# A change to a kernel

A Trainium2 kernel in raw Bass. Each change is traced through the code before it is run; then its result is given, and at the end why.

## The inputs

From the reference program:

~~~python
kernel_name = 'mk_flamingo_gated_d2_seqx_r4_995c9c'
~~~

The reference program's inputs, by name, type and shape:

~~~text
x: float32 [8, 256, 512]
ctx_2048: float32 [8, 256, 512]
g_xattn: float32 [2]
g_ffn: float32 [2]
L0_xattn_ssm_kernel: float32 [32, 512]
L0_xattn_D: float32 [32]
L0_ffn_w1: float32 [2048, 512]
L0_ffn_b1: float32 [2048]
L0_ffn_w2: float32 [512, 2048]
L0_ffn_b2: float32 [512]
L1_xattn_theta_w: float32 [128, 256]
L1_xattn_theta_b: float32 [128]
L1_xattn_phi_w: float32 [128, 256]
L1_xattn_phi_b: float32 [128]
L1_xattn_g_w: float32 [128, 256]
L1_xattn_g_b: float32 [128]
L1_xattn_ln_gamma: float32 [128, 512]
L1_xattn_ln_beta: float32 [128, 512]
L1_xattn_out_w: float32 [256, 128]
L1_xattn_out_b: float32 [256]
L1_ffn_w1: float32 [2048, 512]
L1_ffn_g1: float32 [512]
L1_ffn_w2: float32 [2048, 512]
L1_ffn_g2: float32 [512]
L1_ffn_w3: float32 [512, 2048]
L1_ffn_g3: float32 [2048]
~~~

## The kernel

This version passes the check below. Parts that the changes do not touch are left out, as marked.

~~~python
from contextlib import ExitStack, contextmanager
import concourse.bass as bass
from concourse import mybir
F32 = mybir.dt.float32
BF16 = mybir.dt.bfloat16
I16 = mybir.dt.int16
ALU = mybir.AluOpType
ACT = mybir.ActivationFunctionType
AX = mybir.AxisListType.X
RED = bass.bass_isa.ReduceOp
ds = bass.ds
P = 128
# ... lines 13 to 20 left out
    def done(self, ins):
        ins.then_inc(self.sem, 1)
        self.k += 1
    def wait(self):
        self.eng.wait_ge(self.sem, self.base + self.k)
    @contextmanager
    def loop(self, times, per):
        outer, before = self.base, self.k
# ... lines 29 to 33 left out
def flamingo_gated_block(nc, x_d, ctx_d, g_xattn_d, g_ffn_d, ssm_d, D_d, fw1_d, fb1_d, fw2_d, fb2_d,
                         theta_w_d, theta_b_d, phi_w_d, phi_b_d, g_w_d, g_b_d, gamma_d, beta_d,
                         out_w_d, out_b_d, bw1_d, bg1_d, bw2_d, bg2_d, bw3_d, bg3_d, out_d):
    NB, DM, L = x_d.shape
    HEADS = ssm_d.shape[0]
    HD = DM // HEADS
    FF = fw1_d.shape[0]
# ... lines 41 to 43 left out
    FT = FF // P
# ... lines 45 to 49 left out
    PAIRS = HD * 4 + HD // 2
# ... lines 51 to 56 left out
    with ExitStack() as ctx:
# ... lines 58 to 63 left out
        def cut(kib, words, dt=F32):
            a = arena[:, int(kib * KB):int(kib * KB) + words]
            return a if dt == F32 else a.bitcast(dt)
        turn = sb("turn", [P, 16 * KB])
        x_res = cut(0, NT * L).rearrange("p (t l) -> p t l", t=NT)
        ctxT = cut(32, ROWS * DM).rearrange("p (r c) -> p r c", r=ROWS)
        xn1 = cut(32, NT * L).rearrange("p (t l) -> p t l", t=NT)
        qT = cut(64, ROWS * DM).rearrange("p (r c) -> p r c", r=ROWS)
        ctx_nat = cut(96, NT * L).rearrange("p (t l) -> p t l", t=NT)
        raw = [cut(160, 2048), cut(168, 2048), cut(112, 2048), cut(120, 2048)]
        kv = cut(96, 2 * LB * NB * PAIRS).rearrange("p (s b n) -> p s b n", s=2, b=LB)
        at = 96 + 2 * LB * NB * PAIRS * 4 / 1024
        cdup = cut(at, 2 * ROWS * 12).rearrange("p (s r i) -> p s r i", s=2, r=ROWS)
        at += 2 * ROWS * 12 * 4 / 1024
        qdup = cut(at, 2 * ROWS * 16).rearrange("p (s r i) -> p s r i", s=2, r=ROWS)
        at += 2 * ROWS * 16 * 4 / 1024
        assert at <= 130
        hid = cut(0, NG * FT * L).rearrange("p (q f n) -> p q f n", q=NG, f=FT)
        order2 = [(q + 2) % NG for q in range(NG)]
        gated = cut(96, P)
        junk1 = cut(98, G * L).rearrange("p (j l) -> p j l", j=G)
        tmp1 = cut(98, NT * L * 3 // 8).rearrange("p (j l) -> p j l", l=L)
        xqT = cut(128, 4096, BF16).rearrange("p (k n) -> p k n", k=LB)
        fw1T = cut(144, 4096, BF16).rearrange("p (k f) -> p k f", k=LB)
        fw2T = cut(160, 4096, BF16).rearrange("p (f o) -> p f o", f=FT)
        hq = cut(128, 8192, BF16).rearrange("p (s f n) -> p s f n", s=2, f=FT)
        ctx3 = cut(32, NT * L).rearrange("p (t l) -> p t l", t=NT)
# ... lines 91 to 96 stand in the diff
        gx = cut(80, 2 * L).rearrange("p (s b l) -> p s b l", s=2, b=4)
        prob = cut(84, 2 * 4 * L).rearrange("p (s b t) -> p s b t", s=2, b=4)
        probT = cut(100, 4 * L).rearrange("p (b t) -> p b t", b=4)
        hln = [cut(108, L), cut(110, L), cut(160, L)]
        sil = cut(32, 4 * L).rearrange("p (c n) -> p c n", c=4)
        junk = cut(40, 2048)
        xg = cut(48, 2 * L).rearrange("p (j n) -> p j n", j=2)
        xq4T = cut(52, 2 * 512, BF16).rearrange("p (s k n) -> p s k n", s=2, k=8)
        qi4 = turn[:, 3072:3584].bitcast(I16)
        qb4 = turn[:, 3584:4096].bitcast(BF16)
        hh = cut(64, 2 * 2048).rearrange("p (s n) -> p s n", s=2)
        hg = cut(80, 2 * 2048).rearrange("p (s n) -> p s n", s=2)
        hqi = cut(96, 1024, I16)
        hqb = cut(100, 1024, BF16)
        hqT = cut(104, 1024, BF16).rearrange("p (f n) -> p f n", f=FT)
        g12 = cut(164, 2 * L).rearrange("p (j n) -> p j n", j=2)
        g3 = cut(168, 2048)
        wqi = turn[:, 0:2048].bitcast(I16).rearrange("p (s n) -> p s n", s=2)
        wqb = turn[:, 2048:4096].bitcast(BF16).rearrange("p (s n) -> p s n", s=2)
        x0 = turn[:, 0:4 * L].rearrange("p (s l) -> p s l", s=4)
        toep = cut(130, 4 * L).rearrange("p (s l) -> p s l", s=4)
        prod, half = [[m.rearrange("p (r n) -> p r n", r=ROWS) for m in (turn[:, a:a + ROWS * 32], turn[:, a + 1024:a + 1024 + ROWS * 32])]
                      for a in (0, 2048)]
        w2i = turn[:, 2048:3072].bitcast(I16)
        w2b = turn[:, 3072:4096].bitcast(BF16)
        hqi2 = turn[:, 0:2048].bitcast(I16).rearrange("p (s n) -> p s n", s=2)
# ... lines 123 to 138 left out
        sw2 = sb("sw2", [P, LB])
        iw2 = sb("iw2", [P, LB])
        sw2b = sb("sw2b", [P, L])
        diag = sw2b.rearrange("p (c n) -> p c n", c=LB)
        b2b = sb("b2b", [P, L])
        bn2 = sb("bn2", [P, 2, G, 6])
        mv2 = sb("mv2", [P, 2, G, 2])
        ve = sb("ve", [P, G])
        rstd2 = sb("rstd2", [P, 2, G])
        bn, mv, rstd = bn2[:, 0], mv2[:, 0], rstd2[:, 0]
        nmean = sb("nmean", [P, G])
        shift2 = sb("shift2", [P, 2, G])
        neg1 = sb("neg1", [P, G])
        row_sum = sb("row_sum", [P, G])
        neg_mean = sb("neg_mean", [P, G])
        sq_sum = sb("sq_sum", [P, G])
        amax = sb("amax", [P, NT])
        am1 = sb("am1", [P, 2])
        amg = sb("amg", [P, 2])
        sx = sb("sx", [P, 2])
        isx = sb("isx", [P, 2])
        s1 = sb("s1", [P, FT])
        hmax = sb("hmax", [P, NT + G - 1])
        late = sb("late", [P, 2048])
        wT3 = late[:, 0:8 * P].rearrange("p (n k) -> p n k", n=8)
        gamma = late[:, 1024:1536]
        beta = late[:, 1536:2048]
        raw2 = [late[:, :], turn[:, 0:2048]]
        tint = late[:, 0:1024].bitcast(I16).rearrange("p (s n) -> p s n", s=4)
        tbf = late[:, 0:1024].bitcast(BF16).rearrange("p (s n) -> p s n", s=4)
        traw = [cut(138, L), cut(140, L), cut(142, L), late[:, 1024:1536]]
        w3raw = cut(100, 8 * P).rearrange("p (n k) -> p n k", n=8)
        cols3 = sb("cols3", [P, 4])
        gbb = sb("gbb", [P, LAT])
        asum = sb("asum", [P, 3, FT])
        scol = sb("scol", [P, 3])
        stot = sb("stot", [P, 3])
        smean = sb("smean", [P, 3])
        inv_s = sb("inv_s", [P, 3])
        ath = sb("ath", [P, 3])
        sm = sb("sm", [P, 12])
        nmx = sb("nmx", [P, 4])
        rsum = sb("rsum", [P, 4])
        rrec = sb("rrec", [P, 4])
        q4 = sb("q4", [P, 36])
        ps = ctx.enter_context(nc.psum_tensor("ps", [P, 8, 512], F32))
        def bank_bf(b, n=1):
            return ps[:, b:b + n, :].rearrange("p b n -> p (b n)").bitcast(BF16)
        kpad_d = nc.dram_tensor("kpad_d", [HEADS, KLEN], F32, kind="Internal").ap()
        tern_d = nc.dram_tensor("tern_d", [3, FF * L], BF16, kind="Internal").ap()
        x1_d = nc.dram_tensor("x1_d", [P, NT, L], F32, kind="Internal").ap()
        names = """consts_set ident_zeroed small_in gate_in k_in kz d_added k_stored
        w2_scaled w2_used w2b_ready w2T_made w2T_out w_used sw_ready wqb_ready wT_made wT_out xn1_ready
        c_rev c_tr c_out q_tr q_out st0 rs0 xn0_ready
# ... lines 193 to 199 stand in the diff
        st4 r4_ready qs_ready qi_ready qb_ready xT_tr xT_out upa_done upb_done
        sil_done h_done sq_done r5_ready hg_done qs3_ready hqi3_ready hqb_ready hT_tr hT_out dn_done fin_done
        stored dve_steps pool_steps act_steps tanh_done swd_ready swb_made swb_out""".split()
        S = {n: sem(n) for n in names}
        x1_back = [sem(f"x1_back{g}") for g in range(NG)]
        w_in = [sem(f"w_in{s}") for s in range(4)]
        w2_in = [sem(f"w2_in{s}") for s in range(2)]
        traw_in = [sem(f"traw_in{s}") for s in range(4)]
        tint_out = [sem(f"tint_out{s}") for s in range(4)]
        toep_in = [sem(f"toep_in{s}") for s in range(2)]
        x_in = [sem(f"x_in{g}") for g in range(NG)]
        c_in = [sem(f"c_in{g}") for g in range(NG)]
        block = ctx.enter_context(nc.Block())
        def bcast_rows(ap, n):
            return bass.AP(ap.tensor, ap.offset, [[0, P], [1, n]])
        order1 = [t for half in range(TB) for t in range(half, NT, TB)]
        pool_adds = [n for n in range(G, NT) if n % 2 == 1]
        def x1_made(eng, n):
            if n in pool_adds:
                eng.wait_ge(S["x1_pool"], pool_adds.index(n) + 1)
            else:
                eng.wait_ge(S["x1_out"], n + 1)
        def w1T_place(c):
            return fw1T[:, :, c * L:(c + 1) * L], bank_bf(2 * c, 2).rearrange("p (k n) -> p k n", k=LB)
        def w2T_place(c):
            return fw2T[:, :, c * P:(c + 1) * P], bank_bf(4 + 2 * (c % 2), 2).rearrange("p (f o) -> p f o", f=FT)
        @block.sync
        def _(sp):
            for g in range(NG):
                sp.dma_start(x_res[:, G * g:G * g + G, :], x_rows[:, G * g:G * g + G, :]).then_inc(x_in[g], 16)
                sp.dma_start(ctx_nat[:, G * g:G * g + G, :], ctx_rows[:, G * g:G * g + G, :]).then_inc(c_in[g], 16)
                if g == 0:
                    sp.dma_start(kpad[:, NPAD:KLEN], ssm_d).then_inc(S["k_in"], 16)
                    sp.dma_start(dcol[:, :], D_d.rearrange("(h o) -> h o", o=1)).then_inc(S["k_in"], 16)
                    sp.dma_start(gates[:, 0:2], bcast_rows(g_xattn_d, 2)).then_inc(S["gate_in"], 16)
                    sp.dma_start(gates[:, 2:4], bcast_rows(g_ffn_d, 2)).then_inc(S["gate_in"], 16)
            sp.wait_ge(S["d_added"], 1)
            sp.dma_start(kpad_d, kpad[:, :]).then_inc(S["k_stored"], 16)
            sp.dma_start(b1[:, :], fb1_d.rearrange("(f p) -> p f", p=P), allow_slow_non_contiguous=True).then_inc(S["small_in"], 16)
            sp.dma_start(b2b[:, :], bcast_rows(fb2_d, L)).then_inc(S["small_in"], 16)
            w1c = fw1_d.rearrange("(c j p) k -> c p j k", j=4, p=P)
            w2c = fw2_d.rearrange("(c p) f -> c p f", p=P)
            for c in range(4):
                if c >= 2:
                    sp.wait_ge(S["c_rev"], G * (c + 1))
                sp.dma_start(raw[c].rearrange("p (j k) -> p j k", j=4), w1c[c]).then_inc(w_in[c], 16)
            tsrc = [bw1_d.rearrange("(r s p) k -> r s p k", s=4, p=P), bw2_d.rearrange("(r s p) k -> r s p k", s=4, p=P),
                    bw3_d.rearrange("(r p) (s k) -> r s p k", p=P, s=4)]
            tdst = [tern_d[w].rearrange("(r s p k) -> r s p k", s=4, p=P, k=L) for w in range(2)]
            tdst.append(tern_d[2].rearrange("(r p s k) -> r s p k", p=P, s=4, k=L))
            def tern_load(w, r, c):
                sp.dma_start(traw[c], tsrc[w][ds(r, 1), c].rearrange("a p k -> (a p) k")).then_inc(traw_in[c], 16)
            def tern_step(second, w, r, more):
                for c in range(4):
                    n = 3 * FT * second + FT * w + 4 * r + c
                    sp.wait_ge(S["tern_used"], n + 1)
                    if more:
                        tern_load(w if not isinstance(r, int) else (w + 1) % 3, r + 1 if not isinstance(r, int) else 0, c)
                    if second:
                        sp.dma_start(tdst[w][ds(r, 1), c].rearrange("a p k -> (a p) k"), tbf[:, c, :]).then_inc(tint_out[c], 16)
            sp.wait_ge(S["c_tr"], NT)
            for c in range(4):
                tern_load(0, 0, c)
            for second in range(2):
                for w in range(3):
                    with sp.Fori(0, 3) as r:
                        tern_step(second, w, r, True)
                    tern_step(second, w, 3, not (second and w == 2))
            for c in range(4):
                sp.wait_ge(tint_out[c], 16 * 3 * FT // 4)
            sp.dma_start(raw2[0], w2c[0]).then_inc(w2_in[0], 16)
            for g in range(NG):
                t = order1[G * g]
                x1_made(sp, G * g + G - 2)
                x1_made(sp, G * g + G - 1)
                rows = slice(t, t + TB * (G - 1) + 1, TB)
                sp.dma_start(x1_d[:, rows, :], x_res[:, rows, :]).then_inc(S["x1_saved"], 16)
            sp.wait_ge(S["x1_saved"], 16 * NG)
            for c in range(1, LB):
                if c == 1:
                    sp.wait_ge(S["xqb_ready"], NG)
                else:
                    sp.wait_ge(S["w2_used"], c - 1)
                sp.dma_start(raw2[c % 2], w2c[c]).then_inc(w2_in[c % 2], 16)
            for g in range(NG):
                sp.wait_ge(S["hqi_ready"], g + 1)
                if g == 0:
                    sp.wait_ge(S["hq_ready"], 1)
                sp.dma_start(x_res[:, G * g:G * g + G, :], x1_d[:, G * g:G * g + G, :]).then_inc(x1_back[g], 16)
            sp.wait_ge(S["hqi_ready"], 8)
            sp.dma_start(ctx3[:, :, :], ctx_rows).then_inc(S["ctx3_in"], 16)
            sp.wait_ge(S["hqi_ready"], 16)
            for j, w in enumerate((theta_w_d, phi_w_d, g_w_d)):
                sp.dma_start(w3raw[:, 2 * j:2 * j + 2, :], w.rearrange("l (d k) -> l d k", d=2)).then_inc(S["w3_in"], 16)
            sp.dma_start(w3raw[:, 6:8, :], out_w_d.rearrange("(o p) l -> p o l", o=2)).then_inc(S["w3_in"], 16)
            sp.dma_start(cols3[:, 0:1], theta_b_d.rearrange("(p o) -> p o", o=1)).then_inc(S["late_in"], 16)
            sp.dma_start(cols3[:, 1:2], phi_b_d.rearrange("(p o) -> p o", o=1)).then_inc(S["late_in"], 16)
            for o in range(2):
                sp.dma_start(cols3[:, 2 + o:3 + o],
                             out_b_d[o * P:(o + 1) * P].rearrange("(p o) -> p o", o=1)).then_inc(S["late_in"], 16)
            sp.dma_start(gbb[:, :], bcast_rows(g_b_d, LAT)).then_inc(S["late_in"], 16)
            sp.dma_start(gamma, gamma_d).then_inc(S["late_in"], 16)
            sp.dma_start(beta, beta_d).then_inc(S["late_in"], 16)
            def turned(dst, w, n):
                rows = tern_d[w].rearrange("(f k) -> f k", k=L if w < 2 else FF)
                src = rows[n * L:(n + 1) * L, :] if w < 2 else rows[:, n * L:(n + 1) * L]
                sp.dma_start_transpose(dst, src).then_inc(S["bw_in"], 16)
            for n in range(4):
                turned(bw1T[:, :, n * L:(n + 1) * L], 0, n)
            sp.wait_ge(S["mm2_done"], NT)
            for n in range(4):
                turned(bw2T[:, :, n * L:(n + 1) * L], 1, n)
            for n in range(4):
                turned(bw3T[:, 4 * n:4 * n + 4, :], 2, n)
            sp.dma_start(g3, bcast_rows(bg3_d, FF)).then_inc(S["gs_in"], 16)
            sp.dma_start(g12[:, 0, :], bcast_rows(bg1_d, L)).then_inc(S["gs_in"], 16)
            sp.dma_start(g12[:, 1, :], bcast_rows(bg2_d, L)).then_inc(S["gs_in"], 16)
            with sp.Fori(0, NT) as t:
                sp.wait_ge(S["fin_done"], t + 2)
                sp.dma_start(out_rows[:, ds(t, 1), :], x_res[:, ds(t, 1), :]).then_inc(S["stored"], 16)
            sp.wait_ge(S["stored"], 16 * NT)
        @block.gpsimd
        def _(pool):
            po = Steps(pool, S["pool_steps"])
            pool.nop().then_inc(S["kv_ready"], 2)
            pool.memset(kpad[:, 0:NPAD], 0.0).then_inc(S["kz"], 1)
            pool.memset(identf[:, :], 0.0).then_inc(S["ident_zeroed"], 1)
            pool.memset(identb[:, :], 0.0).then_inc(S["ident_zeroed"], 1)
            pool.memset(mean_w[:, :], 1.0 / P).then_inc(S["consts_set"], 1)
            pool.memset(mhalf[:, :], -0.5).then_inc(S["consts_set"], 1)
            pool.memset(eps_ln[:, :], LN_EPS).then_inc(S["consts_set"], 1)
            pool.memset(neg1[:, :], -1.0).then_inc(S["consts_set"], 1)
            for n, value in ((1, 1.0), (2, RMS_EPS)):
                pool.memset(rms_w[:, n:n + 1], value).then_inc(S["consts_set"], 1)
            pool.wait_ge(S["ident_zeroed"], 2)
            for m in (identf, identb):
                pool.affine_select(out=m[:, :], in_=m[:, :], compare_op=ALU.not_equal, fill=1.0, base=0,
                                   pattern=[[-1, P]], channel_multiplier=1).then_inc(S["consts_set"], 1)
            pool.wait_ge(S["consts_set"], 8)
            def rsqrt(dst, var, eps, tmp, ready):
                n = dst.shape[1]
                po.done(pool.tensor_tensor(tmp, var, eps[:, 0:n], ALU.add))
                po.wait()
                pool.tensor_tensor(dst, tmp, mhalf[:, 0:n], ALU.pow).then_inc(ready, 1)
# ... lines 344 to 365 left out
            def pairs(h, u):
                pool.wait_ge(S["cd_ready"], h + 1)
                pool.wait_ge(S["y_ready"], h + 1)
                dst = kv[:, u].rearrange("p b (r n) -> p (b r) n", n=PAIRS)
                a = cdup[:, u, :, 0:8].unsqueeze(2).to_broadcast([P, ROWS, 4, 8])
                shifted = bass.AP(cdup.tensor, cdup[:, u].offset, [list(cdup.ap[0]), [12, ROWS], [1, 4], [1, 8]])
                pool.tensor_tensor(dst[:, :, 0:32].rearrange("p r (d i) -> p r d i", d=4), a, shifted, ALU.mult)
                pool.tensor_tensor(dst[:, :, 32:36], cdup[:, u, :, 0:4], cdup[:, u, :, 4:8],
                                   ALU.mult).then_inc(S["kv_ready"], 1)
            def add_halves(h, u):
# ... lines 376 to 379 left out
                pool.tensor_tensor(qT[:, :, ds(HD * h, HD)], x[:, :, 0:8], x[:, :, 8:16], ALU.add).then_inc(S["o_done"], 1)
# ... lines 381 to 390 left out
            pool.wait_ge(S["bsum_ready"], 1)
            pool.partition_all_reduce(stot[:, :], scol[:, :], P, RED.add).then_inc(S["bsum_all"], 1)
# ... lines 393 to 459 left out
            def ffn_body(t, s, nxt):
                if nxt:
# ... lines 462 to 478 left out
        def _(act):
            ac = Steps(act, S["act_steps"])
            act.nop().then_inc(S["gelu_done"], 4)
            def normalise_tile(dst, t, n, ready):
                g, j = n // G, n % G
                act.activation(dst, x_res[:, t, :], ACT.Identity, scale=rstd2[:, g % 2, j:j + 1],
                               bias=shift2[:, g % 2, j:j + 1]).then_inc(ready, 1)
            def c_copy(t):
                b, half = t // 2, t % 2
                act.wait_ge(S["c_tr"], t + 1)
                dst = ctxT[:, :, half * P:(half + 1) * P].rearrange("p (l b) c -> p l b c", b=NB)[:, :, b, :]
                act.activation(dst, ps[:, 4 + t % 2, :].rearrange("p (l c) -> p l c", l=LB), ACT.Copy).then_inc(S["c_out"], 1)
# ... lines 491 to 497 left out
            def quant(c):
# ... lines 499 to 501 left out
                for j in range(4):
                    f = 4 * c + j
                    last = act.activation(wqi[:, c % 2, j * L:(j + 1) * L], raw[c][:, j * L:(j + 1) * L],
                                          ACT.Copy, scale=iw1[:, f:f + 1])
                last.then_inc(S["w_used"], 1)
            toeplitz = bass.AP(kpad_d.tensor, kpad_d.offset + NPAD - (P - 1), [[2 * KLEN, HEADS // 2], [1, P], [KLEN, 2], [1, L]])
            def toep_load(r, s):
                act.dma_start(toep[:, 2 * s:2 * s + 2, :],
                              toeplitz[ds(r, 1)].rearrange("a p h l -> (a p) h l")).then_inc(toep_in[s], 16)
            act.wait_ge(S["gate_in"], 32)
            act.activation(tg[:, :], gates[:, :], ACT.Tanh).then_inc(S["tanh_done"], 1)
            act.wait_ge(S["k_stored"], 16)
            toep_load(0, 0)
            toep_load(1, 1)
            act.wait_ge(S["c_out"], NT)
            def repeat_c(h, u):
                act.wait_ge(S["kv_ready"], h + 1)
                csr = ctxT[:, :, ds(HD * h, HD)]
                act.activation(cdup[:, u, :, 0:8], csr, ACT.Copy)
                act.activation(cdup[:, u, :, 8:12], csr[:, :, 0:4], ACT.Copy).then_inc(S["cd_ready"], 1)
            repeat_c(0, 0)
            act.wait_ge(S["q_tr"], NT)
            for c in range(4):
                quant(c)
            repeat_c(1, 1)
            act.wait_ge(S["q_out"], NT)
            def repeat_q(h, u):
                act.wait_ge(S["prod_done"], h + 1)
                act.activation(qdup[:, u].rearrange("p r (d i) -> p r d i", d=2),
                               qT[:, :, ds(HD * h, HD)].unsqueeze(2).to_broadcast([P, ROWS, 2, 8]),
                               ACT.Copy).then_inc(S["qd_ready"], 1)
            def magnitudes(k, n):
                act.wait_ge(traw_in[n % 4], 16 * (2 * k + n // 4 + 1))
                col = asum.rearrange("p w r -> p (w r)")[:, ds(8 * k + n, 1)]
                act.activation(traw[n % 4], traw[n % 4], ACT.Abs, accum_out=col).then_inc(S["tern_used"], 1)
            def ternary(k):
                w, n = k // FT, k % 4
# ... lines 539 to 548 stand in the diff
                    repeat_c(2 * i + u + 2, u)
                    steps(u)
                if slot is not None:
                    act.wait_ge(S["y_ready"], 2 * i + 4)
                    toep_load(i + 2, slot)
            act.wait_ge(S["w_used"], 4)
            repeat_q(0, 0)
            def sums(i):
                def steps(u):
                    for n in range(4 * u, 4 * u + 4):
                        magnitudes(i, n)
# ... lines 560 to 573 stand in the diff
                    two_heads(2 * i + v2, sums(2 * i + v2), v2)
            two_heads(6, lambda u: None, 0)
            for i in range(7, 15):
                two_heads(i, values(i) if i > 7 else lambda u: values(7)(u) if u else None, i % 2 if i < 14 else None)
            repeat_q(HEADS - 1, 1)
            def x1_copy(n):
                act.wait_ge(S["back_tr"], n + 1)
                dst = tmp1[:, pool_adds.index(n), :] if n in pool_adds else x_res[:, order1[n], :]
                act.activation(dst, ps[:, n % 8, :], ACT.Copy,
                               accum_out=row_sum[:, n:n + 1] if n < G else None).then_inc(S["x1_out"], 1)
            def first_stats():
                act.wait_ge(S["x1_out"], G)
                ac.done(act.activation(neg_mean[:, :], row_sum[:, :], ACT.Copy, scale=-1.0 / L))
                ac.wait()
                for j in range(G):
                    ac.done(act.activation(junk1[:, j, :], x_res[:, order1[j], :], ACT.Square, bias=neg_mean[:, j:j + 1],
                                           accum_out=sq_sum[:, j:j + 1]))
                act.activation(mv2[:, 0, :, 0], neg_mean[:, :], ACT.Copy, scale=-1.0)
                ac.wait()
                act.activation(mv2[:, 0, :, 1], sq_sum[:, :], ACT.Copy, scale=1.0 / L).then_inc(S["st1"], G)
            def normalise_x1(n):
                if n % G == 0:
                    act.wait_ge(S["rs1"], n // G + 1)
                normalise_tile(xn1[:, order1[n], :], order1[n], n, S["xn1_ready"])
            for n in range(G):
                x1_copy(n)
            first_stats()
# ... lines 601 to 607 left out
            def quant_x(g):
# ... lines 609 to 611 left out
                act.activation(wqi[:, g % 2, 0:tiles * L], xn1[:, G * g:G * g + tiles, :].rearrange("p t l -> p (t l)"),
                               ACT.Copy, scale=isx[:, 0:1]).then_inc(S["xqi_ready"], 1)
            def gelu(r, q, tiles):
                for f in tiles:
                    act.wait_ge(S["mm1_done"], FT * r + f + 1)
                    act.activation(hid[:, q, f, :], ps[:, f % 4, :],
                                   ACT.Gelu, bias=b1[:, f:f + 1], scale=s1[:, f:f + 1]).then_inc(S["gelu_done"], 1)
# ... lines 619 to 623 left out
            first, second = range(FT // 2), range(FT // 2, FT)
            gelu(0, 2, first)
# ... lines 626 to 628 left out
            def w2_quant(c):
# ... lines 630 to 632 left out
                act.activation(w2i, raw2[c % 2], ACT.Copy, scale=iw2[:, c:c + 1]).then_inc(S["w2_used"], 1)
# ... lines 634 to 647 left out
            act.activation(*w2T_place(LB - 1), ACT.Copy).then_inc(S["w2T_out"], 1)
            act.wait_ge(S["swb_made"], 1)
            act.activation(sw2b[:, :], ps[:, 1, :], ACT.Copy, scale=float(P)).then_inc(S["swb_out"], 1)
            def quant_h(r, n):
                act.wait_ge(S["sx2_ready"], 1)
                for c in range(4):
# ... lines 654 to 657 left out
                    act.activation(hqi2[:, c % 2, 0:tiles * L],
                                   hid[:, r, 4 * c:4 * c + tiles, :].rearrange("p f n -> p (f n)"),
                                   ACT.Copy, scale=isx[:, 1:2]).then_inc(S["hqi_ready"], 1)
            quant_h(0, 0)
            for r in range(NG):
                if r + 1 < NG:
                    quant_h(r + 1, 0)
                for j in range(G):
                    k = G * r + j
                    act.wait_ge(S["mm2_done"], k + 1)
                    if k >= 2:
                        act.wait_ge(S["x2_done"], 4 + k - 1)
                    act.activation(tmp2[:, k % 2, :], ps[:, 2 * j, :], ACT.Copy).then_inc(S["a_out"], 1)
                if r == NG - 2:
                    act.wait_ge(S["btot_ready"], 1)
                    act.activation(ath[:, :], ath[:, :], ACT.Ln).then_inc(S["ath_ready"], 1)
            act.wait_ge(S["w3_tr"], 1)
            act.activation(wT3[:, :, :].rearrange("p a b -> p (a b)"), ps[:, 0:2, :].rearrange("p a b -> p (a b)"),
                           ACT.Copy).then_inc(S["w3_out"], 1)
            act.wait_ge(S["late_in"], 7 * 16)
            def proj_out(b, p):
                act.wait_ge(S["pj_ready"], 3 * b + 1)
                act.activation(thT[:, p, :], ps[:, 0, :], ACT.Identity, bias=cols3[:, 0:1])
                act.wait_ge(S["pj_ready"], 3 * b + 2)
                act.activation(phx[:, p, :], ps[:, 1, :], ACT.Identity, bias=cols3[:, 1:2]).then_inc(S["th_out"], 1)
            def exps(b, p):
                for k in range(4):
                    act.wait_ge(S["mx_ready"], 4 * b + k + 1)
                    act.activation(prob[:, p, k, :], ps[:, 3 + k, :], ACT.Exp, bias=nmx[:, k:k + 1],
                                   accum_out=rsum[:, k:k + 1]).then_inc(S["exp_done"], 1)
# ... lines 688 to 694 stand in the diff
                        relu(b - 1)
# ... lines 696 to 705 stand in the diff
                    last = act.activation(qi4[:, j * L:(j + 1) * L], xg[:, j, :], ACT.Copy, scale=q4[:, 9 + j:10 + j])
                last.then_inc(S["qi_ready"], 1)
# ... lines 708 to 716 stand in the diff
                act.wait_ge(S["xT_tr"], t + 1)
                act.activation(xq4T[:, s, :, :].rearrange("p k n -> p (k n)"), bank_bf(2), ACT.Copy).then_inc(S["xT_out"], 1)
            def silu(t, s, c):
                act.wait_ge(S["upa_done"], 4 * t + c + 1)
                act.activation(sil[:, c, :], ps[:, 3 + c % 2, :], ACT.Silu,
                               scale=q4[:, 11 + 2 * s:12 + 2 * s]).then_inc(S["sil_done"], 1)
            def h_quant(t, s):
                act.wait_ge(S["qs3_ready"], t + 1)
                for n in range(2):
                    act.activation(hqi[:, n * FF // 2:(n + 1) * FF // 2], hg[:, s, n * FF // 2:(n + 1) * FF // 2], ACT.Copy,
                                   scale=q4[:, 24:25]).then_inc(S["hqi3_ready"], 1)
            def h_out(t):
                for n in range(2):
                    act.wait_ge(S["hT_tr"], 2 * t + n + 1)
                    act.activation(hqT[:, 8 * n:8 * n + 8, :].rearrange("p f n -> p (f n)"), bank_bf(n),
                                   ACT.Copy).then_inc(S["hT_out"], 1)
            def h_squares(t, s, n):
                first, end = ((0, 3), (3, 4))[n]
                act.wait_ge(S["h_done"], 4 * t + end + 2)
                sl = slice(first * L, end * L)
                act.activation(junk[:, sl], hh[:, s, sl], ACT.Square, scale=FF ** -0.5,
                               accum_out=q4[:, 16 + n:17 + n]).then_inc(S["sq_done"], 1)
            def ffn_body(t, s, nxt, prev):
                silu(t, s, 0)
                if prev:
                    h_quant(t - 1, 1 - s)
                silu(t, s, 1)
                silu(t, s, 2)
                if prev:
                    h_out(t - 1)
                if nxt:
                    x_quant(t + 1)
                if not prev:
# ... lines 750 to 752 left out
                if nxt:
# ... lines 754 to 764 left out
        def _(pe):
            pe.nop().then_inc(S["y_ready"], 2)
            pe.wait_ge(S["consts_set"], 8)
            def weight_T(up, src, dst):
                for n in range(16):
                    kk, j = n // 4, n % 4
                    at = j * L + kk * P if up else n * P
                    last = pe.transpose(dst[:, n * P:(n + 1) * P], src[:, at:at + P], identb[:, :])
# ... lines 773 to 808 left out
            for n, t in enumerate(order1):
# ... lines 810 to 821 left out
                for l in range(LB):
                    src = qT[:, l * NB + b, half * P:(half + 1) * P]
                    last = pe.matmul(ps[:, n % 8, l * P:(l + 1) * P], src, gated, start=not added, stop=not added or l == LB - 1)
                last.then_inc(S["back_tr"], 1)
            pe.wait_ge(S["x1_out"], NT)
            def rows_T(g):
# ... lines 828 to 830 left out
                dst = bank_bf(4 + 2 * (g % 2), 2)
                for n in range(16):
                    last = pe.transpose(dst[:, n * P:(n + 1) * P], wqb[:, g % 2, n * P:(n + 1) * P], identb[:, :])
                last.then_inc(S["xq_tr"], 1)
            def mm1(r, tiles):
                pe.wait_ge(S["xq_out"], r + 1)
                for f in tiles:
                    pe.wait_ge(S["gelu_done"], FT * r + f + 1)
                    for k in range(LB):
                        last = pe.matmul(ps[:, f % 4, :], fw1T[:, k, f * P:(f + 1) * P], xqT[:, k, ds(L * r, L)],
# ... lines 841 to 898 left out
            def project(b, p):
                pe.wait_ge(S["x3_done"], 2 * b + 2)
                for d in range(2):
                    last = pe.matmul(ps[:, 0, :], wT3[:, d, :], ctx3[:, ds(2 * b + d, 1), :].rearrange("p a t -> p (a t)"),
# ... lines 903 to 924 left out
            def attn_body(b, p, nxt, prev):
                if nxt:
                    project(b + 1, 1 - p)
                    if prev:
                        out_proj(b - 1, b + 2)
                if nxt:
                    pe.wait_ge(S["pn_ready"], 4 * b + 4)
                    for k in range(4):
                        for tb in range(4):
                            last = prob_T(p, tb, k)
                        last.then_inc(S["pt_tr"], 1)
                else:
                    pe.wait_ge(S["exp_done"], 4 * b + 4)
                    for tb in range(4):
                        pe.wait_ge(S["pn_ready"], 4 * b + tb + 1)
                        for k in range(4):
                            last = prob_T(p, tb, k)
                            if tb == 3:
                                last.then_inc(S["pt_tr"], 1)
                if not nxt:
                    pe.wait_ge(S["nvar_ready"], NB - 1)
                    pe.wait_ge(S["gx_out"], NB)
                    x_T(0)
                    pe.wait_ge(S["ln_ready"], b)
                pe.wait_ge(S["gx_out"], b + 1)
                for k in range(4):
                    pe.wait_ge(S["pt_out"], 4 * b + k + 1)
                    last = pe.matmul(ps[:, 7, :], gx[:, p, k, :], probT[:, k, :], start=(k == 0), stop=(k == 3))
                last.then_inc(S["tx_done"], 1)
                if not nxt:
                    out_proj(b - 1, NB)
                if nxt:
                    scores(b + 1, 1 - p)
                if nxt:
                    pe.wait_ge(S["gx_out"], b + 2)
                    latent_mean(b)
# ... lines 961 to 970 left out
            attn_body(0, 0, True, False)
            with pe.Fori(0, NB // 2 - 1) as i:
                for u in range(2):
                    attn_body(2 * i + 1 + u, (1 + u) % 2, True, True)
            attn_body(NB - 1, 1, False, True)
# ... lines 976 to 983 left out
            def hidden_T(t):
                for n in range(2):
                    pe.wait_ge(S["hqb_ready"], 2 * t + n + 1)
                    for f in range(8):
                        last = pe.transpose(bank_bf(n)[:, f * P:(f + 1) * P], hqb[:, (8 * n + f) * P:(8 * n + f + 1) * P],
                                            identb[:, :])
                    last.then_inc(S["hT_tr"], 1)
            def down(t, first, end):
                if first % 8 == 0:
                    pe.wait_ge(S["hT_out"], 2 * t + first // 8 + 1)
                if first == 0:
                    pe.wait_ge(S["fin_done"], t + 1)
                for f in range(first, end):
                    last = pe.matmul(ps[:, 7, :], hqT[:, f, :], bw3T[:, f, :], start=(f == 0), stop=(f == FT - 1))
                if end == FT:
                    last.then_inc(S["dn_done"], 1)
            def ffn_body(t, s, nxt, prev):
                pe.wait_ge(S["xT_out"], t + 1)
                up(t, s, (0, 1, 2))
                if prev:
                    hidden_T(t - 1)
                up(t, s, (3,))
                if prev:
                    down(t - 1, 0, 8)
                    down(t - 1, 8, 12)
                if nxt:
# ... lines 1010 to 1016 stand in the diff
            up(0, 0, (2, 3))
            out_proj(NB - 1, NB)
            pe.wait_ge(S["nvar_ready"], NB)
            x_T(1)
            with pe.Fori(0, NT // 2 - 1) as i:
                for u in range(2):
                    ffn_body(2 * i + 1 + u, (1 + u) % 2, True, True)
            ffn_body(NT - 1, 1, False, True)
            hidden_T(NT - 1)
            down(NT - 1, 0, 8)
            down(NT - 1, 8, FT)
        @block.vector
        def _(v):
            dv = Steps(v, S["dve_steps"])
            v.nop().then_inc(S["prod_done"], 2)
            v.nop().then_inc(S["w2T_out"], 2)
            v.nop().then_inc(S["o_done"], 2)
            v.nop().then_inc(S["x2_done"], 4)
            v.nop().then_inc(S["x3_done"], 6)
            v.nop().then_inc(S["h_done"], 2)
            v.nop().then_inc(S["fin_done"], 1)
            def settle():
                v.memset(q4[:, 23:24], 0.0)
            def stats(tiles, g, ready, used, made=None):
                u = g % 2
                if g >= 2:
                    v.wait_ge(used, g - 1)
                for j, src in enumerate(tiles):
                    if made:
                        made(j)
                    last = v.bn_stats(bn2[:, u, j, :], src)
# ... lines 1048 to 1051 left out
            def q_copy(t):
                b, half = t // 2, t % 2
                v.wait_ge(S["q_tr"], t + 1)
                dst = qT[:, :, half * P:(half + 1) * P].rearrange("p (l b) c -> p l b c", b=NB)[:, :, b, :]
                v.tensor_copy(dst, ps[:, 6 + t % 2, :].rearrange("p (l c) -> p l c", l=LB)).then_inc(S["q_out"], 1)
# ... lines 1057 to 1068 left out
            def scales(s, i, src, ready):
                dv.done(v.tensor_reduce(s, src, AX, ALU.max, apply_absolute_value=True))
# ... lines 1071 to 1074 left out
            def weights_out(c):
                v.wait_ge(S["wT_made"], c + 1)
                dst, src = w1T_place(c)
                v.tensor_copy(dst, src).then_inc(S["wT_out"], 1)
# ... lines 1079 to 1114 left out
            v.wait_ge(S["tern_used"], 3 * FT)
            v.tensor_reduce(scol[:, :], asum[:, :, :], AX, ALU.add).then_inc(S["bsum_ready"], 1)
            head(12, 0)
            head(13, 1)
            v.wait_ge(S["bsum_all"], 1)
            dv.done(v.tensor_scalar(smean[:, :], stot[:, :], 1.0 / (FF * L), None, ALU.mult))
            dv.wait()
            dv.done(v.tensor_scalar(inv_s[:, :], smean[:, :], QUANT_EPS, None, ALU.add))
            dv.wait()
            v.reciprocal(inv_s[:, :], inv_s[:, :]).then_inc(S["binv_ready"], 1)
# ... lines 1125 to 1162 left out
            def hid_max(n, first):
                v.wait_ge(S["gelu_done"], 4 * n + 4 + 4)
                dv.done(v.tensor_reduce(hmax[:, ds(n, 1)], hid_all[:, ds(first, 4 * L)], AX, ALU.max,
# ... lines 1166 to 1179 left out
            v.tensor_tensor(ath[:, :], ath[:, :], smean[:, :], ALU.mult).then_inc(S["btot_ready"], 1)
# ... lines 1181 to 1235 left out
            def attn_stats(b):
                for d in range(2):
                    last = v.bn_stats(bn[:, d, :], x_res[:, ds(2 * b + d, 1), :].rearrange("p a l -> p (a l)"))
# ... lines 1239 to 1243 left out
            def attn_x(b, p):
                v.wait_ge(S["rs3"], b + 1)
                for d in range(2):
                    last = v.tensor_scalar(xnb[:, p, d, :], x_res[:, ds(2 * b + d, 1), :].rearrange("p a l -> p (a l)"),
# ... lines 1248 to 1266 left out
            v.wait_ge(S["ath_ready"], 1)
# ... lines 1268 to 1310 left out
            def attn_end(b):
                for o in range(2):
                    row = ds(2 * b + o, 1)
# ... lines 1314 to 1318 left out
                for o in range(2):
                    xr = x_res[:, ds(2 * b + o, 1), :].rearrange("p a t -> p (a t)")
                    v.scalar_tensor_tensor(out=xr, in0=tmp3[:, o, :], scalar=tg[:, 1:2], in1=xr,
                                           op0=ALU.mult, op1=ALU.add).then_inc(S["x3_done"], 1)
            def x_stats(t):
                dv.done(v.bn_stats(bn[:, 0, :], x_res[:, ds(t, 1), :].rearrange("p a l -> p (a l)")))
# ... lines 1325 to 1327 left out
            def x_gain(t):
                v.wait_ge(S["st4"], t + 1)
                for j in range(2):
                    dv.done(v.scalar_tensor_tensor(out=xg[:, j, :], in0=x_res[:, ds(t, 1), :].rearrange("p a l -> p (a l)"),
# ... lines 1332 to 1347 left out
            def attn_body(b, p, nxt, nxt2, prev):
                if nxt and not nxt2:
                    v.wait_ge(S["gs_in"], 48)
                    x_stats(0)
                    x_gain(0)
                    x_max(0)
                if nxt2:
                    attn_stats(b + 2)
                if nxt:
                    gx_copy(b + 1, 1 - p)
                if nxt2:
                    attn_x(b + 2, p)
                if prev and nxt:
                    attn_end(b - 1)
                if nxt and not nxt2:
                    x_scales(0, 0)
                if not nxt:
                    x_stats(1)
                    x_gain(1)
                    x_max(1)
                latent_stats(b)
                if not nxt:
                    attn_end(b - 1)
                    x_scales(1, 1)
                if nxt:
                    row_max(b + 1)
                if nxt2:
                    latent_ln(b)
                if nxt:
                    normalise(b + 1, 1 - p)
                if nxt and not nxt2:
                    x_widen(0)
                    latent_ln(b)
# ... lines 1381 to 1386 left out
            attn_body(0, 0, True, True, False)
            with dv.loop(NB // 2 - 2, 2 * 11) as i:
                for u in range(2):
                    attn_body(2 * i + 1 + u, (1 + u) % 2, True, True, True)
            attn_body(NB - 3, 1, True, True, True)
            attn_body(NB - 2, 0, True, False, True)
            attn_body(NB - 1, 1, False, False, True)
# ... lines 1394 to 1414 left out
            def h_widen(t):
                for n in range(2):
                    v.wait_ge(S["hqi3_ready"], 2 * t + n + 1)
                    sl = slice(n * FF // 2, (n + 1) * FF // 2)
                    v.tensor_copy(hqb[:, sl], hqi[:, sl]).then_inc(S["hqb_ready"], 1)
            def finish(t, s):
                v.wait_ge(S["dn_done"], t + 1)
                xr = x_res[:, ds(t, 1), :].rearrange("p a l -> p (a l)")
                v.scalar_tensor_tensor(out=xr, in0=ps[:, 7, :], scalar=q4[:, 25 + s:26 + s], in1=xr,
                                       op0=ALU.mult, op1=ALU.add).then_inc(S["fin_done"], 1)
            def ffn_body(t, s, nxt, nxt2, prev, prev2):
                if prev2:
                    finish(t - 2, s)
                if prev:
                    h_scales(t - 1, 1 - s)
                gate(t, s, 0)
                if nxt and prev:
                    x_gain(t + 1)
                if prev:
                    h_widen(t - 1)
                gate(t, s, 1)
                if not prev:
                    latent_ln(NB - 1)
                if nxt and prev:
# ... lines 1439 to 1443 left out
                if nxt:
                    x_widen(t + 1)
                gate(t, s, 3)
                if not prev:
# ... lines 1448 to 1467 left out
def kernel(**inputs):
# ... lines 1469 to 1473 left out
    for name in _INS:
        a = np.ascontiguousarray(inputs[name])
        arrays[f"in_{name}"] = a
        args.append(nc.dram_tensor(f"in_{name}", a.shape, mybir.dt.from_np(a.dtype), kind="ExternalInput").ap())
    shape = inputs["x"].shape
    args.append(nc.dram_tensor("out_x", shape, F32, kind="ExternalOutput").ap())
    flamingo_gated_block(nc, *args)
    return run_bass_kernel_spmd(nc, [arrays], core_ids=[0]).results[0]["out_x"]
~~~

## The check

Each version is built for the chip and then run in the instruction-level simulator with its race detector on. The run must end, and the outputs must be finite and agree with the reference within bounds. A version can fail by a data race, a semaphore race, a deadlock, NaN or inf, wrong values, a read of memory that it has not written, or a refusal by the build. The simulator fills memory that was never written with NaN and refuses most reads of bytes that still belong to an earlier tile. The race detector takes semaphore waits and drains, with what follows from them, as order. Queue order serves between TensorE's matmuls and transposes, except in the row-tile case below; on another engine it does not order a compute instruction's write after an earlier compute instruction's read, whatever the distance. It also counts as data races, when nothing orders them, two engines on one PSUM bank and 32-partition quadrant, reads included; two matmuls from different row tiles of one tiling mode into one bank and quadrant; and two Pool instructions in which different Q7 cores both read or both write the same 16 partitions, the cores being counted from each operand's start partition. A wait on an engine's compute instruction covers its earlier compute instructions. Most reads of SBUF or PSUM bytes last written under another tensor's name are refused, padding included.

## Change 1, to the kernel above

~~~diff
--- before.py
+++ after.py
@@ -91,6 +91,7 @@
         bw1T = cut(112, 4096, BF16).rearrange("p (k f) -> p k f", k=LB)
         bw2T = cut(128, 4096, BF16).rearrange("p (k f) -> p k f", k=LB)
         bw3T = cut(144, 4096, BF16).rearrange("p (f o) -> p f o", f=FT)
+        bw_all = cut(112, 3 * 4096).rearrange("p (n k) -> p n k", n=12)
         xnb = cut(64, 2 * 2 * L).rearrange("p (s d l) -> p s d l", s=2, d=2)
         thT = cut(72, 2 * L).rearrange("p (s t) -> p s t", s=2)
         phx = cut(76, 2 * L).rearrange("p (s t) -> p s t", s=2)
@@ -193,7 +194,7 @@
         kv_ready y_ready cd_ready qd_ready prod_done o_done tern_used
         gated_made back_tr x1_out x1_pool b2_ready xb_added st1 rs1 x1_saved amax_ready amax_all sx_ready s1_ready xqi_ready xqb_ready xq_tr xq_out
         mm1_done gelu_done hmax_ready hmax_all sx2_ready hqi_ready hq_ready mm2_done a_out x2_done
-        bsum_ready bsum_all binv_ready bw_in btot_ready ath_ready
+        bsum_ready bsum_all binv_ready bw_in bw_ready btot_ready ath_ready
         w3_in w3_tr w3_out late_in gs_in ctx3_in
         st3 rs3 xn3_ready pj_ready th_out gx_out sc_ready mx_ready exp_done pn_ready pt_tr pt_out tx_done
         stat_in stat_done nvar_ready rsx_ready ln_ready relu_done wt_done x3_done
@@ -539,10 +540,7 @@
                 act.wait_ge(traw_in[n], 16 * (3 * FT // 4 + k // 4 + 1))
                 if k >= 4:
                     act.wait_ge(tint_out[n], 16 * (k // 4))
-                ac.done(act.activation(tint[:, n, :], traw[n], ACT.Tanh, scale=inv_s[:, w:w + 1]))
-            def widen(k):
-                ac.wait()
-                act.activation(tbf[:, k % 4, :], tint[:, k % 4, :], ACT.Copy).then_inc(S["tern_used"], 1)
+                act.activation(tint[:, n, :], traw[n], ACT.Tanh, scale=inv_s[:, w:w + 1]).then_inc(S["tern_used"], 1)
             def two_heads(i, steps, slot):
                 for u in range(2):
                     repeat_q(2 * i + u + 1, 1 - u)
@@ -560,14 +558,11 @@
                 return steps
             def values(i):
                 def steps(u):
-                    first = max(0, 16 * (2 * i + u - 15) // 5)
-                    last = 16 * (2 * i + u - 14) // 5
-                    if first == 0:
-                        act.wait_ge(S["binv_ready"], 1)
-                    for k in range(first, last):
-                        ternary(k)
-                    for k in range(first, last):
-                        widen(k)
+                    for k in range(16 * (2 * i + u - 15) // 5, 16 * (2 * i + u - 14) // 5):
+                        if k == 0:
+                            act.wait_ge(S["binv_ready"], 1)
+                        if k >= 0:
+                            ternary(k)
                 return steps
             with act.Fori(0, 3) as i:
                 for v2 in range(2):
@@ -688,7 +683,10 @@
             def relu(b):
                 act.wait_ge(S["ln_ready"], b + 1)
                 act.activation(hln[2], hln[1], ACT.Relu).then_inc(S["relu_done"], 1)
-            def attn_body(b, p, nxt, prev):
+            def values_widen(n):
+                w = bw_all[:, ds(n, 1), :].rearrange("p a k -> p (a k)")
+                act.activation(w.bitcast(BF16), w.bitcast(I16), ACT.Copy).then_inc(S["bw_ready"], 1)
+            def attn_body(b, p, nxt, prev, widen=None):
                 if nxt:
                     proj_out(b + 1, 1 - p)
                     if prev:
@@ -696,10 +694,14 @@
                 for k in range(4):
                     act.wait_ge(S["pt_tr"], 4 * b + k + 1)
                     act.activation(probT[:, k, :], ps[:, 3 + k, :], ACT.Copy).then_inc(S["pt_out"], 1)
+                if widen is not None:
+                    values_widen(widen)
                 if nxt:
                     exps(b + 1, 1 - p)
                 else:
                     relu(b - 1)
+                if widen is not None:
+                    values_widen(widen + 1)
             def x_quant(t):
                 act.wait_ge(S["qs_ready"], t + 1)
                 for j in range(2):
@@ -708,9 +710,10 @@
             proj_out(0, 0)
             exps(0, 0)
             attn_body(0, 0, True, False)
+            act.wait_ge(S["bw_in"], 16 * 12)
             with act.Fori(0, NB // 2 - 1) as i:
                 for u in range(2):
-                    attn_body(2 * i + 1 + u, (1 + u) % 2, True, True)
+                    attn_body(2 * i + 1 + u, (1 + u) % 2, True, True, 4 * i + 2 * u)
             x_quant(0)
             attn_body(NB - 1, 1, False, True)
             def x_out(t, s):
@@ -1010,7 +1013,7 @@
                     x_T(t + 1)
                 if prev:
                     down(t - 1, 12, FT)
-            pe.wait_ge(S["bw_in"], 16 * 12)
+            pe.wait_ge(S["bw_ready"], 12)
             pe.wait_ge(S["xT_out"], 1)
             up(0, 0, (0, 1))
             latent_mean(NB - 1)
~~~

### Trace

1. The diff, hunk by hunk.
 - `bw_all` is a new view of `arena` at 112 KiB, 3*4096 words seen as 12 rows.
 - `bw_ready` is a new semaphore.
 - `ternary` loses its `ac.done`, and the Tanh itself now raises `tern_used`; `widen` is gone.
 - `values` loses its second loop, and its first-trip guard becomes `k == 0`.
 - `values_widen(n)` is new on ScalarE: I16 to BF16 in place on row n of `bw_all`. `attn_body` takes `widen` and calls it twice.
 - ScalarE gains `act.wait_ge(S["bw_in"], 16 * 12)`; the loop passes `4 * i + 2 * u`.
 - TensorE waits on `bw_ready` >= 12 in place of `bw_in` >= 192.

2. Does `bw_all` cover the three weight buffers exactly? `bw1T` is 4096 words at 112, which is 16 KiB, so 112-128; `bw2T` is 128-144 and `bw3T` 144-160. Twelve rows of 1024 words (4 KiB) give 48 KiB, 112-160. `hln[2]` starts at 160 and `hln[1]` ends at 112. No neighbour is touched, and all views belong to `arena`, so the tensor name is unchanged.

3. Are all twelve rows widened once? `xn1` runs from 32 KiB to `qT` at 64 KiB with NT*L words, so with L = 512 NT is 16. `b, half = t // 2, t % 2` then gives NB = 8. The loop runs i = 0..2. Trip (0,0) passes 0 and widens rows 0 and 1; (1,1) passes 6 and widens 6 and 7; (2,1) passes 10 and widens 10 and 11. There are twelve increments, and `pe.wait_ge(S["bw_ready"], 12)` is met exactly. The body is for b = 1..6; `attn_body(0, ...)` and the last one leave `widen` at None.

4. Does the `k` range still cover 0..47? At i = 7, u = 1, 2i+u = 15: range(0, 3), with the `binv_ready` wait at k = 0. For 16: range(3, 6). For 22: 112//5 = 22 to 128//5 = 25. For 29: 224//5 = 44 to 240//5 = 48. The u = 0 step of i = 7 is skipped by the lambda. Every k occurs once and in order.

5. Can the removed `ac.done` and `ac.wait` unbalance `act_steps`? Each removed `done` took its `k` with it, and these calls were in Python loops, not in a hardware loop. Later waits use the smaller `self.k`. The count stays consistent.

6. Is the slot protocol of `tint` still safe? Tanh k writes slot k%4 after `tint_out[n]` >= 16*(k//4). For k = 4 this is 16: the store of k = 0 has landed. SP stores after `tern_used` >= 48+k+1, which Tanh k raises on its own completion. The load into `traw[c]` follows the same wait, so Tanh's read has ended. One store per slot is in flight, so its 16 increments cannot mix with another's. The Trainium skill's DMA page asks for the full 16 per in-flight buffer, and that is what is waited on.

7. What does SP now send? The line is unchanged: `sp.dma_start(tdst[w]..., tbf[:, c, :])`. `tint` and `tbf` are bitcasts of the same `late[:, 0:1024]`. Formerly `widen` put true bf16 values there. Now the bytes are int16: 0 is 0x0000, 1 is 0x0001, -1 is 0xFFFF. Source and `tern_d` are both BF16, so no cast is requested and a byte copy keeps the patterns. `dma_start_transpose` moves 2-byte elements, which fits. On the chip the later I16 read would recover the integers.

8. How does that stand with the check? As bf16, 0xFFFF has exponent all ones and a non-zero mantissa: it is NaN. 0x0001 is only a subnormal. Ternary weights contain -1 wherever Tanh rounds to -1, so negative weights of ordinary size give it. The first store of a `tbf` slot therefore reads, as a bf16 operand, data holding NaN, and writes it to a bf16 DRAM tensor; each `turned` transpose does so again into `bw1T`, `bw2T` and `bw3T`. The check fails a version for NaN, not only in the output, and never-written memory is itself marked by NaN. Whether the simulator tests a DMA's elements by dtype is not printed.

9. Is the in-place widening legal? ScalarE reads I16 in SBUF and writes BF16 in SBUF, 2048 elements at equal addresses and equal size, each 2-byte aligned. The old `widen` did the same conversion over aliased bytes, but with static offsets; here `bitcast` follows a loop-held `ds(n, 1)`. A row is 1024 words and so scales to 2048 half-words cleanly. Nothing printed shows a refusal.

10. Can the new ScalarE wait deadlock? `bw_in` reaches 192 after twelve transposes. SP issues them after `hqi_ready` 16 and `mm2_done` 16. ScalarE's quantisation and its `a_out` copies, which themselves wait for `mm2_done` up to 16, precede the attention part in its queue. No printed SP wait before the transposes needs anything that ScalarE does after the new wait. It closes.

11. Is TensorE ordered after the transposes without its own `bw_in` wait? ScalarE waits for 192 and then widens; its twelfth increment covers the earlier eleven and carries the DMA order along. `up(0, 0, (0, 1))` and every later `down` come after `bw_ready` 12. No race is left there. Twelve DMAs share `bw_in`, but only the full total is waited on.

12. Does TensorE's wait form a cycle? It follows TensorE's last attention body, and row 11 is widened at the end of ScalarE's body for b = 6. ScalarE's waits up to that point are for attention work that TensorE issues before it. No cycle appears.

13. Weighing: ordering, counts, coverage and space all close. What remains is the int16 bits of -1 carried as BF16 through stores and transposes, a NaN pattern certain on every schedule. A purely bytewise simulator would pass it with right values; one that tests the bf16 elements of a DMA stops at the first ternary store. The forecast is NaN on the way, with a pass as the close alternative.

Verdict before the run: it produces NaN or inf (chance of passing: 45 in 100).

### Result

The version produced NaN or inf.

~~~text
NonfiniteError: late has 21777 nan elements, 33.22906494140625%
~~~

## Trying a fix

Step 8 found it: `late` is the source `tbf[:, c, :]`, and 21777 at 33.229 percent implies 65536 elements, one 128 by 512 bf16 slot. A repair can type the ternary data I16 at the store, in `tern_d` and on both sides of each transpose, until `values_widen`.

~~~diff
--- before.py
+++ after.py
@@ -93,4 +93,7 @@
         bw3T = cut(144, 4096, BF16).rearrange("p (f o) -> p f o", f=FT)
         bw_all = cut(112, 3 * 4096).rearrange("p (n k) -> p n k", n=12)
+        bw1i = cut(112, 4096, I16).rearrange("p (k f) -> p k f", k=LB)
+        bw2i = cut(128, 4096, I16).rearrange("p (k f) -> p k f", k=LB)
+        bw3i = cut(144, 4096, I16).rearrange("p (f o) -> p f o", f=FT)
         xnb = cut(64, 2 * 2 * L).rearrange("p (s d l) -> p s d l", s=2, d=2)
         thT = cut(72, 2 * L).rearrange("p (s t) -> p s t", s=2)
@@ -187,5 +190,5 @@
             return ps[:, b:b + n, :].rearrange("p b n -> p (b n)").bitcast(BF16)
         kpad_d = nc.dram_tensor("kpad_d", [HEADS, KLEN], F32, kind="Internal").ap()
-        tern_d = nc.dram_tensor("tern_d", [3, FF * L], BF16, kind="Internal").ap()
+        tern_d = nc.dram_tensor("tern_d", [3, FF * L], I16, kind="Internal").ap()
         x1_d = nc.dram_tensor("x1_d", [P, NT, L], F32, kind="Internal").ap()
         names = """consts_set ident_zeroed small_in gate_in k_in kz d_added k_stored
@@ -258,5 +261,5 @@
                         tern_load(w if not isinstance(r, int) else (w + 1) % 3, r + 1 if not isinstance(r, int) else 0, c)
                     if second:
-                        sp.dma_start(tdst[w][ds(r, 1), c].rearrange("a p k -> (a p) k"), tbf[:, c, :]).then_inc(tint_out[c], 16)
+                        sp.dma_start(tdst[w][ds(r, 1), c].rearrange("a p k -> (a p) k"), tint[:, c, :]).then_inc(tint_out[c], 16)
             sp.wait_ge(S["c_tr"], NT)
             for c in range(4):
@@ -307,10 +310,10 @@
                 sp.dma_start_transpose(dst, src).then_inc(S["bw_in"], 16)
             for n in range(4):
-                turned(bw1T[:, :, n * L:(n + 1) * L], 0, n)
+                turned(bw1i[:, :, n * L:(n + 1) * L], 0, n)
             sp.wait_ge(S["mm2_done"], NT)
             for n in range(4):
-                turned(bw2T[:, :, n * L:(n + 1) * L], 1, n)
+                turned(bw2i[:, :, n * L:(n + 1) * L], 1, n)
             for n in range(4):
-                turned(bw3T[:, 4 * n:4 * n + 4, :], 2, n)
+                turned(bw3i[:, 4 * n:4 * n + 4, :], 2, n)
             sp.dma_start(g3, bcast_rows(bg3_d, FF)).then_inc(S["gs_in"], 16)
             sp.dma_start(g12[:, 0, :], bcast_rows(bg1_d, L)).then_inc(S["gs_in"], 16)
~~~

Every transfer of the integers now has I16 on both sides, so no NaN pattern is read as bf16 and no cast is asked for. The new views cover the same bytes of `arena`, and no count moves. The risk is `dma_start_transpose` on I16: the Trainium skill's DMA page lists bf16 and fp16 as the two-byte types of the transpose, so a refusal is possible. A second fault behind the first store is the smaller risk. Chance of passing: 77 in 100.

The patched version passed the check.

The run confirms that I16 passes the store, `tern_d` and the transposes; nothing was run on a chip. The patch only quiets the check: the same bytes move, in the same order, and only the dtypes through which they are read and written change. It gives up no part of the change. No run tested the transpose hunks alone, so their need is not proven. `tbf` remains defined, with no printed use.

## Why change 1 failed

The deciding rule is the check's: NaN on the way fails, and the simulator applies it to an operand in the dtype of the view through which it is read, here the BF16 view `tbf` of the F32 tensor `late`. Before the change, `widen` had made the slots true bf16 before `tern_used` let SP store them. On a chip (not run) the form of change 1 should be harmless: the Trainium skill's DMA page makes a cast only of differing dtypes, here both BF16, and `values_widen` reads the bytes as I16.

The trace in hindsight. The forecast was right. Step 8 decided it, with step 7's finding that int16 bits lie in the slots read through `tbf`. This statement of step 10 is false: "SP issues them after `hqi_ready` 16 and `mm2_done` 16". The first four of the twelve transposes, into `bw1T`, come before `sp.wait_ge(S["mm2_done"], NT)`; only the last eight follow it. The deadlock conclusion is not affected. Step 12 is too broad in saying that ScalarE's waits up to row 11 are for attention work that TensorE issues: the new `act.wait_ge(S["bw_in"], 16 * 12)` is among them, and SP's transposes raise `bw_in`. Its conclusion holds, since the patched version has the same waits and its run ended. The doubt left open in steps 8 and 13, whether the simulator tests a DMA's elements by dtype, is settled by the message, as far as the unnamed instruction allows. The patched version keeps the late widening, the twelve `bw_ready` increments and the shared `tint` slots, and passed. No second fault showed.

To carry over. When a change moves a dtype conversion to a later stage, check every DMA, DRAM tensor and `dma_start_transpose` view in between: for this check, the bits that such a DMA now carries must not read as NaN or inf in the dtype of the view through which it reads them, and integer -1 read as bf16 is NaN.
